# A change to a kernel

A Trainium2 kernel in Tile for eight cores. Each change is traced through the code before it is run; then its result is given, and at the end why.

## The inputs

From the reference program:

~~~python
kernel_name = 'mk_decoder_preln_d1_seqx_r4_de38f0'
~~~

The reference program's inputs, by name, type and shape, before any split over the cores:

~~~text
x: bfloat16 [2, 1024, 256]
ctx_768: bfloat16 [2, 64, 192]
L0_attn_Wq: bfloat16 [256, 256]
L0_attn_Wk: bfloat16 [256, 256]
L0_attn_Wv: bfloat16 [256, 256]
L0_attn_Wo: bfloat16 [256, 256]
L0_attn_W_down_kv: bfloat16 [256, 64]
L0_attn_W_up_k: bfloat16 [64, 256]
L0_attn_W_up_v: bfloat16 [64, 256]
L0_xattn_q_w: bfloat16 [256, 256]
L0_xattn_q_b: bfloat16 [256]
L0_xattn_kv_w: bfloat16 [192, 512]
L0_xattn_kv_b: bfloat16 [512]
L0_xattn_proj_w: bfloat16 [256, 256]
L0_xattn_proj_b: bfloat16 [256]
L0_ffn_Wr: bfloat16 [256, 16]
L0_ffn_Wg: bfloat16 [16, 256, 128]
L0_ffn_Wu: bfloat16 [16, 256, 128]
L0_ffn_Wd: bfloat16 [16, 128, 256]
L0_ffn_Sg: bfloat16 [256, 256]
L0_ffn_Su: bfloat16 [256, 256]
L0_ffn_Sd: bfloat16 [256, 256]
~~~

## The kernel

This version passes the check below.

~~~python
import ml_dtypes
import numpy as np
import concourse.bass as bass
from concourse import mybir
from concourse.libnrt import PhysicalAddress, get_dma_mask_from_physical, logical_to_physical_core_id
ACT = mybir.ActivationFunctionType
ALU = mybir.AluOpType
AX = mybir.AxisListType
F32 = mybir.dt.float32
BF = mybir.dt.bfloat16
F16 = mybir.dt.float16
U32 = mybir.dt.uint32
RATE = 0.01 * 0.01
SHIFT = 30.0
EPS = 1e-5
def input_shard_spec():
    return {"x": ("core_a", None, None), "ctx_768": ("core_a", None, None)}
def _tables():
    j = np.arange(1024, dtype=np.float64)
    f = np.zeros((4, 128, 1160), np.float64)
    for r in range(4):
        up = (j + 256 * r < 1024).astype(np.float64)
        up[:256] = 1.0
        plus = up * np.exp(-RATE * j)
        minus = (1 - up) * np.exp(RATE * (j - 1024))
        cols = np.r_[0:256, 392:1160]
        f[r, :64, cols] = plus[:, None]
        f[r, 64:, cols] = minus[:, None]
        f[r, 64:, 256:384] = np.exp(RATE * j[:128])
        f[r, :, 384:392] = (1.0 / (plus + minus)).reshape(8, 128).T
    i = np.arange(256, dtype=np.float64)
    sg = np.exp(RATE * np.stack([i, -i])) / 16.0
    g = np.repeat(sg, 64, axis=0)
    k = np.arange(128)
    small = np.zeros((128, 154))
    small[:, 0:128] = np.minimum(1.0, np.exp(2 * RATE * (k[:, None] - k[None, :])))
    small[k, 128 + k // 16] = 1
    small[k, 136 + k // 64] = 1
    small[:, 138:154] = np.arange(16)
    sel = np.zeros((128, 8, 2, 64))
    for h in range(16):
        sel[h, h // 2, h % 2, :] = -1
    f32 = lambda a, *s: np.ascontiguousarray(a.reshape(*s), dtype=np.float32)
    return (
        f32(f, 512, 1160),
        f32(g, 128, 256),
        f32(small, 128, 154),
        np.ascontiguousarray(sel.reshape(128, 1024)).astype(ml_dtypes.bfloat16),
        np.eye(128, dtype=np.float16),
        np.eye(128).astype(ml_dtypes.bfloat16),
    )
def kernel(tc, ins, outs):
    nc = tc.nc
    out = outs[0]
    V, S, G, T, SP = nc.vector, nc.scalar, nc.gpsimd, nc.tensor, nc.sync
    ftab, gtab, stab, selt, idt, idbt = [
        nc.inline_tensor(a, name=f"tab{n}") for n, a in enumerate(_tables())
    ]
    from contextlib import ExitStack
    with ExitStack() as es:
        cp = es.enter_context(tc.tile_pool(name="const", bufs=1))
        wp = es.enter_context(tc.tile_pool(name="work", bufs=2))
        pp_ = es.enter_context(tc.tile_pool(name="probs", bufs=4))
        ps_s = es.enter_context(tc.tile_pool(name="ps_s", bufs=2, space=bass.MemoryType.PSUM))
        ps_o = es.enter_context(tc.tile_pool(name="ps_o", bufs=1, space=bass.MemoryType.PSUM))
        ps_m = es.enter_context(tc.tile_pool(name="ps_m", bufs=2, space=bass.MemoryType.PSUM))
        def ctile(shape, dt, name):
            return cp.tile(shape, dt, name=name, tag=name)
        def mps(shape, dt=F32):
            return ps_m.tile(shape, dt, name="mps", tag="mps")
        x = ins["x"]
        pid = SP.partition_id()
        r4 = SP.snap(pid % 4)
        xr = [ctile([128, 2, 256], BF, f"xr{p}") for p in range(4)]
        def load_x(p):
            SP.dma_start(
                out=xr[p][:],
                in_=x[0, bass.ds(((r4 + p) % 4) * 256, 256), :].rearrange("(t p) d -> p t d", p=128),
            )
        def load(eng, shape, src, name, dt=BF):
            t = ctile(shape, dt, name)
            eng.dma_start(out=t[:], in_=src)
            return t
        wupk = ctile([128, 256], BF, "wupk")
        wupv = ctile([128, 256], BF, "wupv")
        fac = ctile([128, 1160], F32, "fac")
        load_x(0)
        ident = load(S, [128, 128], idt[:, :], "ident", F16)
        S.dma_start(out=wupk[0:64, :], in_=ins["L0_attn_W_up_k"][:, :])
        wq = load(S, [128, 2, 256], ins["L0_attn_Wq"].rearrange("(p j) n -> p j n", j=2), "wq")
        wk = load(S, [128, 2, 256], ins["L0_attn_Wk"].rearrange("(p j) n -> p j n", j=2), "wk")
        wv = load(S, [128, 2, 256], ins["L0_attn_Wv"].rearrange("(p j) n -> p j n", j=2), "wv")
        wd_ = load(S, [128, 2, 64], ins["L0_attn_W_down_kv"].rearrange("(m p) c -> p m c", p=128), "wdn")
        small = load(SP, [128, 154], stab[:, :], "small", F32)
        mt, mk, mv_, iota = small[:, 0:128], small[:, 128:136], small[:, 136:138], small[:, 138:154]
        gt = load(SP, [128, 256], gtab[:, :], "gt", F32)
        SP.dma_start(out=fac[:, 0:392], in_=ftab[bass.ds(r4 * 128, 128), 0:392])
        SP.dma_start(out=wupv[0:64, :], in_=ins["L0_attn_W_up_v"][:, :])
        SP.dma_start(out=wupv[64:128, :], in_=ins["L0_attn_W_up_v"][:, :])
        for p in range(1, 4):
            load_x(p)
        SP.dma_start(out=fac[:, 392:1160], in_=ftab[bass.ds(r4 * 128, 128), 392:1160])
        identb = load(SP, [128, 128], idbt[:, :], "identb", BF)
        ctx = load(SP, [64, 192], ins["ctx_768"][0], "ctx")
        kvw = ctile([128, 2, 512], BF, "kvw")
        SP.dma_start(out=kvw[:, 0, :], in_=ins["L0_xattn_kv_w"][0:128, :])
        SP.dma_start(out=kvw[0:64, 1, :], in_=ins["L0_xattn_kv_w"][128:192, :])
        brow = ctile([128, 4, 256], BF, "brow")
        wo = load(SP, [128, 2, 256], ins["L0_attn_Wo"].rearrange("(c p) n -> p c n", p=128), "wo")
        qw = load(SP, [128, 2, 256], ins["L0_xattn_q_w"].rearrange("(p j) n -> p j n", j=2), "qw")
        pw = load(SP, [128, 2, 256], ins["L0_xattn_proj_w"].rearrange("(c p) n -> p c n", p=128), "pw")
        sel = load(SP, [128, 8, 128], selt.rearrange("p (a b) -> p a b", a=8), "sel", BF)
        wr = load(SP, [128, 2, 16], ins["L0_ffn_Wr"].rearrange("(p j) e -> p j e", j=2), "wr")
        sgw = load(SP, [128, 2, 256], ins["L0_ffn_Sg"].rearrange("(p j) n -> p j n", j=2), "sgw")
        suw = load(SP, [128, 2, 256], ins["L0_ffn_Su"].rearrange("(p j) n -> p j n", j=2), "suw")
        sdw = load(SP, [128, 2, 256], ins["L0_ffn_Sd"].rearrange("(c p) n -> p c n", p=128), "sdw")
        wg, wu, wd = [], [], []
        for q in range(4):
            es4 = slice(4 * q, 4 * q + 4)
            wg.append(load(SP, [128, 4, 2, 128], ins["L0_ffn_Wg"][es4].rearrange("e (p j) n -> p e j n", j=2), f"wg{q}"))
            wu.append(load(SP, [128, 4, 2, 128], ins["L0_ffn_Wu"][es4].rearrange("e (p j) n -> p e j n", j=2), f"wu{q}"))
            wd.append(load(SP, [128, 4, 256], ins["L0_ffn_Wd"][es4].rearrange("e f n -> f e n"), f"wd{q}"))
        mhalf = ctile([128, 2], F32, "mhalf")
        V.memset(mhalf[:], -0.5)
        warm = ctile([128, 2], F32, "warm")
        V.memset(warm[:], 1.0)
        G.tensor_tensor(out=warm[:], in0=warm[:], in1=mhalf[:], op=ALU.pow)
        V.memset(wupk[64:128, :], 0.0)
        vaug = ctile([128, 8, 16, 17], F16, "vaug")
        V.memset(vaug[:, :, :, 16:17], 1.0)
        zer = ctile([128, 272], F16, "zer")
        V.memset(zer[:], 0.0)
        upT = mps([128, 2, 64])
        for c in range(2):
            T.matmul(upT[:, c, :], wupk[:, c * 128 : (c + 1) * 128], ident[:, 0:64])
        bd = ctile([128, 2, 8, 64], F16, "bd")
        for c in range(2):
            V.tensor_tensor(out=bd[:, c], in0=upT[:, c, :].unsqueeze(1).to_broadcast([128, 8, 64]), in1=mk.unsqueeze(2).to_broadcast([128, 8, 64]), op=ALU.mult)
        wqT = ctile([128, 2, 2, 128], F16, "wqT")
        tp = mps([128, 2, 2, 128])
        for c in range(2):
            for j in range(2):
                T.matmul(tp[:, c, j, :], wq[:, j, c * 128 : (c + 1) * 128], ident[:])
        S.copy(out=wqT[:], in_=tp[:])
        wkvT = ctile([128, 2, 2, 128], F16, "wkvT")
        tp = mps([128, 2, 2, 128])
        for m in range(2):
            for j in range(2):
                T.matmul(tp[:, m, j, :], wk[:, j, m * 128 : (m + 1) * 128], ident[:], start=True, stop=False)
                T.matmul(tp[:, m, j, :], wv[:, j, m * 128 : (m + 1) * 128], ident[:], start=False, stop=True)
        S.copy(out=wkvT[:], in_=tp[:])
        mq = ctile([128, 2, 2, 8, 2, 64], F16, "mq")
        for c in range(2):
            mp = ps_s.tile([128, 2, 512], F32, name="s", tag="s")
            for j in range(2):
                T.matmul(mp[:, j, :], wqT[:, c, j, :], bd[:, c].rearrange("p h c -> p (h c)"))
            for j in range(2):
                (V.tensor_copy if j else S.copy)(out=mq[:, j, c, :, 0, :], in_=mp[:, j, :].rearrange("p (h c) -> p h c", c=64))
                V.tensor_copy(out=mq[:, j, c, :, 1, :], in_=mq[:, j, c, :, 0, :])
        wkd = ctile([128, 2, 2, 64], F16, "wkd")
        wps = mps([128, 2, 64])
        for j in range(2):
            for m in range(2):
                T.matmul(wps[:, j, :], wkvT[:, m, j, :], wd_[:, m, :], start=(m == 0), stop=(m == 1))
        S.copy(out=wkd[:], in_=wps[:].unsqueeze(2).to_broadcast([128, 2, 2, 64]))
        def layernorm_T(src, n, eng, tag):
            st = wp.tile([128, n, 6], F32, name="st", tag="st" + tag)
            mv = wp.tile([128, n, 2], F32, name="mvv", tag="mvv" + tag)
            for i in range(n):
                V.bn_stats(out=st[:, i, :], in_=src[i])
            for i in range(n):
                V.bn_aggr(out=mv[:, i, :], in_=st[:, i, :])
            ve = wp.tile([128, n], F32, name="ve", tag="ve" + tag)
            V.tensor_scalar(out=ve[:], in0=mv[:, :, 1], scalar1=EPS, scalar2=None, op0=ALU.add)
            rs = wp.tile([128, n], F32, name="rs", tag="rs" + tag)
            G.tensor_tensor(out=rs[:], in0=ve[:], in1=mhalf[:, 0:n], op=ALU.pow)
            xh = wp.tile([128, n, 256], F16, name="xh", tag="xh" + tag)
            for i in range(n):
                V.tensor_scalar(out=xh[:, i, :], in0=src[i], scalar1=mv[:, i, 0:1], scalar2=rs[:, i : i + 1], op0=ALU.subtract, op1=ALU.mult)
            tp = mps([128, 2, n * 128], F16)
            for i in range(n):
                for j in range(2):
                    T.transpose(tp[:, j, i * 128 : (i + 1) * 128], xh[:, i, :].rearrange("p (d j) -> p j d", j=2)[:, j, :], ident[:])
            return tp
        xT = [ctile([128, 2, 256], F16, f"xT{p}") for p in range(4)]
        lat = [ctile([128, 256], F16, f"lat{p}") for p in range(4)]
        latb = ctile([128, 128], F16, "latb")
        qa = [ctile([128, 16, 128], F16, f"qa{t}") for t in range(2)]
        def make_q(t):
            for g in range(4):
                qp = mps([128, 4, 128])
                for hh in range(4):
                    h = 4 * g + hh
                    for j in range(2):
                        T.matmul(qp[:, hh, :], mq[:, j, h // 8, h % 8].rearrange("p a c -> p (a c)"), xT[0][:, j, t * 128 : (t + 1) * 128], start=(j == 0), stop=(j == 1))
                V.tensor_tensor(out=qa[t][:, 4 * g : 4 * g + 4, :], in0=qp[:], in1=gt[:, t * 128 : (t + 1) * 128].unsqueeze(1).to_broadcast([128, 4, 128]), op=ALU.mult)
        def make_kv(p):
            tp = layernorm_T([xr[p][:, 0, :], xr[p][:, 1, :]], 2, V, "a")
            if p == 0:
                S.copy(out=xT[p][:, 0, :], in_=tp[:, 0, :])
                V.tensor_copy(out=xT[p][:, 1, :], in_=tp[:, 1, :])
            else:
                V.tensor_copy(out=xT[p][:], in_=tp[:])
            lp = mps([128, 256])
            for j in range(2):
                T.matmul(lp[:], wkd[:, j].rearrange("p a c -> p (a c)"), xT[p][:, j, :], start=(j == 0), stop=(j == 1))
            c0 = 0 if p == 0 else 392 + (p - 1) * 256
            V.tensor_tensor(out=lat[p][:], in0=lp[:], in1=fac[:, c0 : c0 + 256], op=ALU.mult)
            if p == 0:
                make_q(0)
                V.tensor_tensor(out=latb[:], in0=lp[:, 0:128], in1=fac[:, 256:384], op=ALU.mult)
            vp = mps([128, 2, 256])
            for t in range(2):
                T.matmul(vp[:, t, :], lat[p][:, t * 128 : (t + 1) * 128], wupv[:])
            for t in range(2):
                kt = 2 * p + t
                V.tensor_scalar(out=vaug[:, kt, :, 0:16], in0=vp[:, t, :].rearrange("p (h d) -> p h d", d=16), scalar1=fac[:, 384 + kt : 385 + kt], scalar2=None, op0=ALU.mult)
        o_ps = {}
        def open_o(t):
            o = ps_o.tile([128, 16, 17], F32, name=f"o{t}", tag=f"o{t}")
            T.matmul(o[:].rearrange("p h d -> p (h d)"), zer[:, 0:128], zer[:], start=True, stop=False, skip_group_check=True)
            o_ps[t] = o
        def attn(t, kt, last):
            for half in range(2):
                s = ps_s.tile([128, 2, 512], F32, name="s", tag="s")
                for gi in range(2):
                    g = 2 * half + gi
                    lhs = latb[:] if (t == 1 and kt == 0) else lat[kt // 2][:, (kt % 2) * 128 : (kt % 2) * 128 + 128]
                    T.matmul(s[:, gi, :], lhs, qa[t][:, 4 * g : 4 * g + 4, :].rearrange("p h q -> p (h q)"))
                src = s[:].rearrange("p a n -> p (a n)")
                if kt == t:
                    sd = wp.tile([128, 1024], F32, name="sd", tag="sd")
                    V.tensor_tensor(out=sd[:].rearrange("p (h q) -> p h q", q=128), in0=s[:].rearrange("p a (h q) -> p (a h) q", q=128), in1=mt.unsqueeze(1).to_broadcast([128, 8, 128]), op=ALU.mult)
                    src = sd[:]
                pr = pp_.tile([128, 8, 128], BF, name="pr", tag="pr")
                S.activation(out=pr[:].rearrange("p h q -> p (h q)"), in_=src, func=ACT.Exp, bias=-SHIFT)
                for hh in range(8):
                    h = half * 8 + hh
                    T.matmul(o_ps[t][:, h, :], pr[:, hh, :], vaug[:, kt, h, :], start=False, stop=last, skip_group_check=True)
        def normalise(o, t, name):
            rl = wp.tile([128, 16], F32, name="rl", tag="rl")
            V.reciprocal(out=rl[:], in_=o[:, :, 16])
            on = wp.tile([128, 256], F16, name="on", tag="on")
            V.tensor_tensor(out=on[:].rearrange("p (h d) -> p h d", d=16), in0=o[:, :, 0:16], in1=rl[:].unsqueeze(2).to_broadcast([128, 16, 16]), op=ALU.mult)
            tp = mps([128, 2, 128], F16)
            for c in range(2):
                T.transpose(tp[:, c, :], on[:, c * 128 : (c + 1) * 128], ident[:])
            oT = wp.tile([128, 2, 128], F16, name="oT", tag="oT")
            V.tensor_copy(out=oT[:], in_=tp[:])
            return oT
        kbd = ctile([128, 2, 512], F16, "kbd")
        vbd = ctile([128, 8, 34], F16, "vbd")
        brow_ld = [(0, ins["L0_xattn_q_b"][:].unsqueeze(0)), (1, ins["L0_xattn_kv_b"][0:256].unsqueeze(0)), (2, ins["L0_xattn_kv_b"][256:512].unsqueeze(0)), (3, ins["L0_xattn_proj_b"][:].unsqueeze(0))]
        mpad = [ctile([128, 128], BF, f"mpad{t}") for t in range(2)]
        ones = ctile([128, 128], F16, "ones")
        cT = ctile([128, 2, 2, 64], BF, "cT")
        def more_consts():
            G.memset(kvw[64:128, 1, :], 0.0)
            G.memset(brow[:], 0.0)
            for i, src in brow_ld:
                SP.dma_start(out=brow[0:1, i, :], in_=src)
            G.memset(ones[:], 1.0)
            G.memset(cT[:], 0.0)
            for t in range(2):
                G.memset(mpad[t][:], 0.0)
        def cross_prep():
            ctp = mps([128, 2, 64], BF)
            T.transpose(ctp[:, 0, :], ctx[:, 0:128], identb[0:64, 0:64])
            T.transpose(ctp[0:64, 1, :], ctx[:, 128:192], identb[0:64, 0:64])
            V.tensor_copy(out=cT[:, 0, :, :], in_=ctp[:, 0, :].unsqueeze(1).to_broadcast([128, 2, 64]))
            V.tensor_copy(out=cT[0:64, 1, :, :], in_=ctp[0:64, 1, :].unsqueeze(1).to_broadcast([64, 2, 64]))
            for gg in range(2):
                kp = mps([128, 64])
                for c in range(2):
                    T.matmul(kp[:], kvw[:, c, gg * 128 : (gg + 1) * 128], cT[:, c, 0, :], start=(c == 0), stop=False)
                T.matmul(kp[:], brow[:, 1, gg * 128 : (gg + 1) * 128], ones[:, 0:64], start=False, stop=True)
                V.tensor_tensor(out=kbd[:, gg].rearrange("p (h k) -> p h k", k=64), in0=kp[:].unsqueeze(1).to_broadcast([128, 8, 64]), in1=mk.unsqueeze(2).to_broadcast([128, 8, 64]), op=ALU.mult)
            vp = mps([128, 256])
            for c in range(2):
                T.matmul(vp[:], cT[:, c].rearrange("p a k -> p (a k)"), kvw[:, c, 256:512], start=(c == 0), stop=False)
            T.matmul(vp[:], ones[:], brow[:, 2, :], start=False, stop=True)
            v5 = vbd[:].rearrange("p a (b d) -> p a b d", d=17)
            for b in range(2):
                V.tensor_scalar(out=v5[:, :, b, 0:16], in0=vp[:].rearrange("p (a b d) -> p a b d", b=2, d=16)[:, :, b, :], scalar1=mv_[:, b : b + 1], scalar2=None, op0=ALU.mult)
                V.tensor_copy(out=v5[:, :, b, 16:17], in_=mv_[:, b : b + 1].unsqueeze(1).to_broadcast([128, 8, 1]))
        x2 = [ctile([128, 256], F32, f"x2_{t}") for t in range(2)]
        xT3 = [ctile([128, 2, 128], F16, f"xT3_{t}") for t in range(2)]
        cw = [ctile([128, 16], F16, f"cw{t}") for t in range(2)]
        def chain(t):
            oT = normalise(o_ps[t], t, "a")
            ap = mps([128, 256])
            for c in range(2):
                T.matmul(ap[:], oT[:, c, :], wo[:, c, :], start=(c == 0), stop=(c == 1))
            x1 = wp.tile([128, 256], F32, name="x1", tag="x1")
            V.tensor_tensor(out=x1[:], in0=ap[:], in1=xr[0][:, t, :], op=ALU.add)
            tp = layernorm_T([x1[:]], 1, V, "b")
            x2T = wp.tile([128, 2, 128], F16, name="x2T", tag="x2T")
            V.tensor_copy(out=x2T[:], in_=tp[:])
            qp = mps([128, 2, 128])
            for gg in range(2):
                for j in range(2):
                    T.matmul(qp[:, gg, :], qw[:, j, gg * 128 : (gg + 1) * 128], x2T[:, j, :], start=(j == 0), stop=False)
                T.matmul(qp[:, gg, :], brow[:, 0, gg * 128 : (gg + 1) * 128], ones[:], start=False, stop=True)
            q2 = wp.tile([128, 2, 128], F16, name="q2", tag="q2")
            V.tensor_scalar(out=q2[:], in0=qp[:], scalar1=0.25, scalar2=None, op0=ALU.mult)
            for gg in range(2):
                sn = mps([128, 8, 64])
                T.matmul(sn[:].rearrange("p h k -> p (h k)"), q2[:, gg, :], kbd[:, gg, :])
                V.tensor_reduce(out=mpad[t][:, gg * 8 : gg * 8 + 8], in_=sn[:], axis=AX.X, op=ALU.max)
            mtp = mps([128, 128], BF)
            T.transpose(mtp[:], mpad[t][:], identb[:])
            mT = wp.tile([128, 128], BF, name="mT", tag="mT")
            V.tensor_copy(out=mT[:], in_=mtp[:])
            p2 = wp.tile([128, 8, 128], BF, name="p2", tag="p2")
            for gg in range(2):
                st = mps([128, 4, 128])
                for a in range(4):
                    T.matmul(st[:, a, :], kbd[:, gg, a * 128 : (a + 1) * 128], q2[:, gg, :], start=True, stop=False)
                    T.matmul(st[:, a, :], sel[:, gg * 4 + a, :], mT[:], start=False, stop=True)
                S.activation(out=p2[:, gg * 4 : gg * 4 + 4, :], in_=st[:], func=ACT.Exp)
            o2 = mps([128, 16, 17])
            for a in range(8):
                T.matmul(o2[:, 2 * a : 2 * a + 2, :].rearrange("p h d -> p (h d)"), p2[:, a, :], vbd[:, a, :])
            oT2 = normalise(o2, t, "b")
            pp = mps([128, 256])
            for c in range(2):
                T.matmul(pp[:], oT2[:, c, :], pw[:, c, :], start=(c == 0), stop=False)
            T.matmul(pp[:], ones[:], brow[:, 3, :], start=False, stop=True)
            V.tensor_tensor(out=x2[t][:], in0=pp[:], in1=x1[:], op=ALU.add)
            tp = layernorm_T([x2[t][:]], 1, V, "c")
            V.tensor_copy(out=xT3[t][:], in_=tp[:])
            rp = mps([128, 16])
            for j in range(2):
                T.matmul(rp[:], xT3[t][:, j, :], wr[:, j, :], start=(j == 0), stop=(j == 1))
            lg = wp.tile([128, 16], F32, name="lg", tag="lg")
            V.tensor_copy(out=lg[:], in_=rp[:])
            m8 = wp.tile([128, 8], F32, name="m8", tag="m8")
            V.max(out=m8[:], in_=lg[:])
            i8 = wp.tile([128, 8], U32, name="i8", tag="i8")
            V.max_index(out=i8[:], in_max=m8[:], in_values=lg[:])
            i8f = wp.tile([128, 2], F32, name="i8f", tag="i8f")
            V.tensor_copy(out=i8f[:], in_=i8[:, 0:2])
            nm = wp.tile([128, 1], F32, name="nm", tag="nm")
            V.tensor_scalar(out=nm[:], in0=m8[:, 0:1], scalar1=-1.0, scalar2=None, op0=ALU.mult)
            ex = wp.tile([128, 16], F32, name="ex", tag="ex")
            sm = wp.tile([128, 1], F32, name="sm", tag="sm")
            S.activation(out=ex[:], in_=lg[:], func=ACT.Exp, bias=nm[:], accum_out=sm[:])
            rsm = wp.tile([128, 1], F32, name="rsm", tag="rsm")
            V.reciprocal(out=rsm[:], in_=sm[:])
            s0 = wp.tile([128, 16], F32, name="s0", tag="s0")
            V.tensor_scalar(out=s0[:], in0=iota, scalar1=i8f[:, 0:1], scalar2=None, op0=ALU.is_equal)
            s1 = wp.tile([128, 16], F32, name="s1", tag="s1")
            V.scalar_tensor_tensor(out=s1[:], in0=iota, scalar=i8f[:, 1:2], in1=s0[:], op0=ALU.is_equal, op1=ALU.add)
            V.scalar_tensor_tensor(out=cw[t][:], in0=ex[:], scalar=rsm[:], in1=s1[:], op0=ALU.mult, op1=ALU.mult)
        ot = [ctile([128, 256], BF, f"ot{t}") for t in range(2)]
        cbs = [ctile([128, 16, 128], F16, f"cbs{t}") for t in range(2)]
        def cbcast(t):
            for grp in range(4):
                cb = mps([128, 4, 128])
                for e in range(4):
                    T.matmul(cb[:, e, :], cw[t][:, grp * 4 + e : grp * 4 + e + 1].to_broadcast([128, 128]), ident[:])
                (S.copy if t and grp % 2 else V.tensor_copy)(out=cbs[t][:, 4 * grp : 4 * grp + 4, :], in_=cb[:])
        def ffn(t):
            y = ps_o.tile([128, 256], F32, name=f"y{t}", tag=f"o{t}")
            nu = 0
            per = 4 if t else 2
            groups = [None] + [list(range(b, b + per)) for b in range(0, 16, per)]
            for grp in groups:
                n = 2 if grp is None else per
                if t:
                    gu = ps_s.tile([128, 2, 4, 128], F32, name="s", tag="s")[:, :, 0:n, :]
                else:
                    gu = mps([128, 2, n, 128])
                gp, up = gu[:, 0], gu[:, 1]
                for dst, wa, sa in ((gp, wg, sgw), (up, wu, suw)):
                    for e in range(n):
                        for j in range(2):
                            lhs = sa[:, j, e * 128 : (e + 1) * 128] if grp is None else wa[grp[e] // 4][:, grp[e] % 4, j, :]
                            T.matmul(dst[:, e, :], lhs, xT3[t][:, j, :], start=(j == 0), stop=(j == 1))
                th = wp.tile([128, n, 128], F16, name="th", tag="th")
                S.activation(out=th[:], in_=gp, func=ACT.Tanh, scale=0.5)
                h1 = wp.tile([128, n, 128], BF, name="h1", tag="h1")
                V.scalar_tensor_tensor(out=h1[:], in0=th[:], scalar=1.0, in1=gp, op0=ALU.add, op1=ALU.mult)
                us = wp.tile([128, n, 128], BF, name="us", tag="us")
                if grp is None or t:
                    S.activation(out=us[:], in_=up, func=ACT.Copy, scale=0.5)
                    if grp is not None:
                        uc = wp.tile([128, n, 128], BF, name="uc", tag="uc")
                        V.tensor_tensor(out=uc[:], in0=us[:], in1=cbs[t][:, grp[0] : grp[0] + n, :], op=ALU.mult)
                        us = uc
                else:
                    V.scalar_tensor_tensor(out=us[:], in0=up, scalar=0.5, in1=cbs[t][:, grp[0] : grp[0] + n, :], op0=ALU.mult, op1=ALU.mult)
                h2 = wp.tile([128, n, 128], BF, name="h2", tag="h2")
                (V if t else G).tensor_tensor(out=h2[:], in0=h1[:], in1=us[:], op=ALU.mult)
                for e in range(n):
                    rhs = sdw[:, e, :] if grp is None else wd[grp[e] // 4][:, grp[e] % 4, :]
                    T.matmul(y[:], h2[:, e, :], rhs, start=(nu == 0), stop=(nu == 17))
                    nu += 1
            V.tensor_tensor(out=ot[t][:], in0=y[:], in1=x2[t][:], op=ALU.add)
        every = [ctile([128, 8, 256], BF, f"every{t}") for t in range(2)]
        ov = out.rearrange("b (r t p) d -> p t (b r) d", t=2, p=128)
        def send(cc, t):
            recv = cc.sems[t]
            for arm in tc.SwitchCoreId([mybir.EngineType.Pool, mybir.EngineType.SP], n=512):
                me = arm.logical % 8
                if me == 0:
                    cc.wait_entry_barrier(synchronizes=[every[t][:]])
                    inc = 0
                    for r in range(1, 8):
                        ph = logical_to_physical_core_id(arm.logical + r, arm.node_id_4, trn_type="TRN2")
                        inc += bin(get_dma_mask_from_physical(ph, int(arm) % 128)).count("1")
                    SP.dma_start(out=ov[:, t, 0, :], in_=ot[t][:])
                    cc.wait_inc(recv, inc, acquire=[every[t][:]])
                    SP.dma_start(out=ov[:, t, 1:8, :], in_=every[t][:, 1:8, :])
                else:
                    ph = logical_to_physical_core_id(arm.logical - me, arm.node_id_4, trn_type="TRN2")
                    pa = PhysicalAddress.from_phys(ph, node_id=arm.node_id_4)
                    cc.remote_dma(
                        every[t][:, me, :], ot[t][:], remote_sem=recv, pid=pa.pnc, routing_id=pa.rid,
                        dma_engine_mask=get_dma_mask_from_physical(int(arm) % 128, ph),
                    )
        with tc.collective(replica_groups=[list(range(8))], shared_outs=[e[:] for e in every], sems=2) as cc:
            make_kv(0)
            open_o(0)
            for kt in (1, 0):
                attn(0, kt, False)
            more_consts()
            for p in range(1, 4):
                make_kv(p)
                for kt in (2 * p, 2 * p + 1):
                    attn(0, kt, kt == 7)
            make_q(1)
            cross_prep()
            chain(0)
            cbcast(0)
            ffn(0)
            open_o(1)
            for kt in range(8):
                attn(1, kt, kt == 7)
            chain(1)
            cbcast(1)
            ffn(1)
            send(cc, 0)
            send(cc, 1)
~~~

## The check

Each version is built for the chip and then run in the instruction-level simulator with its race detector on. The run must end, and the outputs must be finite and agree with the reference within bounds. A version can fail by a data race, a semaphore race, a deadlock, NaN or inf, wrong values, a read of memory that it has not written, or a refusal by the build. The simulator fills memory that was never written with NaN and refuses most reads of bytes that still belong to an earlier tile. Tile gives a tile its slot at its first write; tiles of one tag take their slots in the order in which the code first writes them, while other ready work may be reordered; a deadlock over slots is found when the kernel is built.

## Change 1, to the kernel above

~~~diff
--- before.py
+++ after.py
@@ -120,105 +120,139 @@
             wg.append(load(SP, [128, 4, 2, 128], ins["L0_ffn_Wg"][es4].rearrange("e (p j) n -> p e j n", j=2), f"wg{q}"))
             wu.append(load(SP, [128, 4, 2, 128], ins["L0_ffn_Wu"][es4].rearrange("e (p j) n -> p e j n", j=2), f"wu{q}"))
             wd.append(load(SP, [128, 4, 256], ins["L0_ffn_Wd"][es4].rearrange("e f n -> f e n"), f"wd{q}"))
+        PEN = mybir.EngineType
         mhalf = ctile([128, 2], F32, "mhalf")
         V.memset(mhalf[:], -0.5)
         warm = ctile([128, 2], F32, "warm")
         V.memset(warm[:], 1.0)
         G.tensor_tensor(out=warm[:], in0=warm[:], in1=mhalf[:], op=ALU.pow)
+        wact = ctile([128, 2], F32, "wact")
+        S.activation(out=wact[:], in_=mhalf[:], func=ACT.Exp)
         V.memset(wupk[64:128, :], 0.0)
+        zer = ctile([128, 512], F16, "zer")
+        V.memset(zer[:], 0.0)
         vaug = ctile([128, 8, 16, 17], F16, "vaug")
         V.memset(vaug[:, :, :, 16:17], 1.0)
-        zer = ctile([128, 272], F16, "zer")
-        V.memset(zer[:], 0.0)
-        upT = mps([128, 2, 64])
-        for c in range(2):
-            T.matmul(upT[:, c, :], wupk[:, c * 128 : (c + 1) * 128], ident[:, 0:64])
-        bd = ctile([128, 2, 8, 64], F16, "bd")
-        for c in range(2):
-            V.tensor_tensor(out=bd[:, c], in0=upT[:, c, :].unsqueeze(1).to_broadcast([128, 8, 64]), in1=mk.unsqueeze(2).to_broadcast([128, 8, 64]), op=ALU.mult)
-        wqT = ctile([128, 2, 2, 128], F16, "wqT")
-        tp = mps([128, 2, 2, 128])
-        for c in range(2):
+        def ln_stats(src, name):
+            st = wp.tile([128, 6], F32, name="st" + name, tag="st" + name)
+            mv = wp.tile([128, 2], F32, name="mvv" + name, tag="mvv" + name)
+            ve = wp.tile([128, 1], F32, name="ve" + name, tag="ve" + name)
+            rs = wp.tile([128, 1], F32, name="rs" + name, tag="rs" + name)
+            V.bn_stats(out=st[:], in_=src)
+            V.bn_aggr(out=mv[:], in_=st[:])
+            V.tensor_scalar(out=ve[:], in0=mv[:, 1:2], scalar1=EPS, scalar2=None, op0=ALU.add)
+            G.tensor_tensor(out=rs[:], in0=ve[:], in1=mhalf[:, 0:1], op=ALU.pow)
+            return mv, rs
+        def ln_apply(eng, src, mv, rs, name):
+            xh = wp.tile([128, 256], F16, name="xh" + name, tag="xh" + name)
+            eng.tensor_scalar(out=xh[:], in0=src, scalar1=mv[:, 0:1], scalar2=rs[:], op0=ALU.subtract, op1=ALU.mult)
+            return xh
+        def ln_T(tp, xh):
             for j in range(2):
-                T.matmul(tp[:, c, j, :], wq[:, j, c * 128 : (c + 1) * 128], ident[:])
-        S.copy(out=wqT[:], in_=tp[:])
-        wkvT = ctile([128, 2, 2, 128], F16, "wkvT")
-        tp = mps([128, 2, 2, 128])
-        for m in range(2):
-            for j in range(2):
-                T.matmul(tp[:, m, j, :], wk[:, j, m * 128 : (m + 1) * 128], ident[:], start=True, stop=False)
-                T.matmul(tp[:, m, j, :], wv[:, j, m * 128 : (m + 1) * 128], ident[:], start=False, stop=True)
-        S.copy(out=wkvT[:], in_=tp[:])
-        mq = ctile([128, 2, 2, 8, 2, 64], F16, "mq")
-        for c in range(2):
-            mp = ps_s.tile([128, 2, 512], F32, name="s", tag="s")
-            for j in range(2):
-                T.matmul(mp[:, j, :], wqT[:, c, j, :], bd[:, c].rearrange("p h c -> p (h c)"))
-            for j in range(2):
-                (V.tensor_copy if j else S.copy)(out=mq[:, j, c, :, 0, :], in_=mp[:, j, :].rearrange("p (h c) -> p h c", c=64))
-                V.tensor_copy(out=mq[:, j, c, :, 1, :], in_=mq[:, j, c, :, 0, :])
-        wkd = ctile([128, 2, 2, 64], F16, "wkd")
-        wps = mps([128, 2, 64])
-        for j in range(2):
-            for m in range(2):
-                T.matmul(wps[:, j, :], wkvT[:, m, j, :], wd_[:, m, :], start=(m == 0), stop=(m == 1))
-        S.copy(out=wkd[:], in_=wps[:].unsqueeze(2).to_broadcast([128, 2, 2, 64]))
-        def layernorm_T(src, n, eng, tag):
-            st = wp.tile([128, n, 6], F32, name="st", tag="st" + tag)
-            mv = wp.tile([128, n, 2], F32, name="mvv", tag="mvv" + tag)
-            for i in range(n):
-                V.bn_stats(out=st[:, i, :], in_=src[i])
-            for i in range(n):
-                V.bn_aggr(out=mv[:, i, :], in_=st[:, i, :])
-            ve = wp.tile([128, n], F32, name="ve", tag="ve" + tag)
-            V.tensor_scalar(out=ve[:], in0=mv[:, :, 1], scalar1=EPS, scalar2=None, op0=ALU.add)
-            rs = wp.tile([128, n], F32, name="rs", tag="rs" + tag)
-            G.tensor_tensor(out=rs[:], in0=ve[:], in1=mhalf[:, 0:n], op=ALU.pow)
-            xh = wp.tile([128, n, 256], F16, name="xh", tag="xh" + tag)
-            for i in range(n):
-                V.tensor_scalar(out=xh[:, i, :], in0=src[i], scalar1=mv[:, i, 0:1], scalar2=rs[:, i : i + 1], op0=ALU.subtract, op1=ALU.mult)
-            tp = mps([128, 2, n * 128], F16)
-            for i in range(n):
-                for j in range(2):
-                    T.transpose(tp[:, j, i * 128 : (i + 1) * 128], xh[:, i, :].rearrange("p (d j) -> p j d", j=2)[:, j, :], ident[:])
+                T.transpose(tp[:, j, :], xh[:].rearrange("p (d j) -> p j d", j=2)[:, j, :], ident[:])
+        def layernorm_T(src):
+            mv, rs = ln_stats(src, "c")
+            xh = ln_apply(V, src, mv, rs, "c")
+            tp = mps([128, 2, 128], F16)
+            ln_T(tp, xh)
             return tp
         xT = [ctile([128, 2, 256], F16, f"xT{p}") for p in range(4)]
         lat = [ctile([128, 256], F16, f"lat{p}") for p in range(4)]
         latb = ctile([128, 128], F16, "latb")
+        qT = [ctile([128, 2, 128], F16, f"qT{t}") for t in range(2)]
         qa = [ctile([128, 16, 128], F16, f"qa{t}") for t in range(2)]
-        def make_q(t):
-            for g in range(4):
-                qp = mps([128, 4, 128])
-                for hh in range(4):
-                    h = 4 * g + hh
-                    for j in range(2):
-                        T.matmul(qp[:, hh, :], mq[:, j, h // 8, h % 8].rearrange("p a c -> p (a c)"), xT[0][:, j, t * 128 : (t + 1) * 128], start=(j == 0), stop=(j == 1))
-                V.tensor_tensor(out=qa[t][:, 4 * g : 4 * g + 4, :], in0=qp[:], in1=gt[:, t * 128 : (t + 1) * 128].unsqueeze(1).to_broadcast([128, 4, 128]), op=ALU.mult)
-        def make_kv(p):
-            tp = layernorm_T([xr[p][:, 0, :], xr[p][:, 1, :]], 2, V, "a")
-            if p == 0:
-                S.copy(out=xT[p][:, 0, :], in_=tp[:, 0, :])
-                V.tensor_copy(out=xT[p][:, 1, :], in_=tp[:, 1, :])
-            else:
-                V.tensor_copy(out=xT[p][:], in_=tp[:])
-            lp = mps([128, 256])
+        bd = ctile([128, 2, 8, 2, 64], F16, "bd")
+        wkvT = ctile([128, 2, 2, 128], F16, "wkvT")
+        wkd = ctile([128, 2, 2, 64], F16, "wkd")
+        def q_proj(t):
+            qp = mps([128, 2, 128])
+            for c in range(2):
+                for j in range(2):
+                    T.matmul(qp[:, c, :], wq[:, j, c * 128 : (c + 1) * 128], xT[0][:, j, t * 128 : (t + 1) * 128], start=(j == 0), stop=(j == 1))
+            (V.tensor_copy if t else S.copy)(out=qT[t][:], in_=qp[:])
+        def q_absorb(t, g, pool=None):
+            qp = mps([128, 4, 128])
+            c = g // 2
+            for hh in range(4):
+                T.matmul(qp[:, hh, :], bd[:, c, 4 * (g % 2) + hh].rearrange("p a c -> p (a c)"), qT[t][:, c, :])
+            V.tensor_tensor(out=qa[t][:, 4 * g : 4 * g + 4, :], in0=qp[:], in1=gt[:, t * 128 : (t + 1) * 128].unsqueeze(1).to_broadcast([128, 4, 128]), op=ALU.mult)
+        def fcol(p):
+            return 0 if p == 0 else 392 + (p - 1) * 256
+        def lat_mm(p, cols, dup=False):
+            lo, hi = cols
+            lp = mps([128, hi - lo])
             for j in range(2):
-                T.matmul(lp[:], wkd[:, j].rearrange("p a c -> p (a c)"), xT[p][:, j, :], start=(j == 0), stop=(j == 1))
-            c0 = 0 if p == 0 else 392 + (p - 1) * 256
-            V.tensor_tensor(out=lat[p][:], in0=lp[:], in1=fac[:, c0 : c0 + 256], op=ALU.mult)
-            if p == 0:
-                make_q(0)
-                V.tensor_tensor(out=latb[:], in0=lp[:, 0:128], in1=fac[:, 256:384], op=ALU.mult)
+                T.matmul(lp[:], wkd[:, j].rearrange("p a c -> p (a c)"), xT[p][:, j, lo:hi], start=(j == 0), stop=(j == 1))
+            V.tensor_tensor(out=lat[p][:, lo:hi], in0=lp[:], in1=fac[:, fcol(p) + lo : fcol(p) + hi], op=ALU.mult)
+            if dup:
+                V.tensor_tensor(out=latb[:], in0=lp[:], in1=fac[:, 256:384], op=ALU.mult)
+        def v_up(p):
             vp = mps([128, 2, 256])
             for t in range(2):
                 T.matmul(vp[:, t, :], lat[p][:, t * 128 : (t + 1) * 128], wupv[:])
             for t in range(2):
                 kt = 2 * p + t
                 V.tensor_scalar(out=vaug[:, kt, :, 0:16], in0=vp[:, t, :].rearrange("p (h d) -> p h d", d=16), scalar1=fac[:, 384 + kt : 385 + kt], scalar2=None, op0=ALU.mult)
+        def prologue():
+            wtile = ps_s.tile([128, 2, 512], F32, name="s", tag="s")
+            for i in range(6):
+                T.matmul(wtile[:, i % 2, :], zer[:, 0:128], zer[:])
+            upT = mps([128, 2, 64])
+            for c in range(2):
+                T.matmul(upT[:, c, :], wupk[:, c * 128 : (c + 1) * 128], ident[:, 0:64])
+            def mkbd(c):
+                V.tensor_tensor(out=bd[:, c, :, 0, :], in0=upT[:, c, :].unsqueeze(1).to_broadcast([128, 8, 64]), in1=mk.unsqueeze(2).to_broadcast([128, 8, 64]), op=ALU.mult)
+                V.tensor_copy(out=bd[:, c, :, 1, :], in_=bd[:, c, :, 0, :])
+            mkbd(0)
+            tp = ps_s.tile([128, 2, 512], F32, name="s", tag="s")[:, 0].rearrange("p (m j d) -> p m j d", m=2, j=2)
+            for m in range(2):
+                for j in range(2):
+                    T.matmul(tp[:, m, j, :], wk[:, j, m * 128 : (m + 1) * 128], ident[:], start=True, stop=False)
+                    T.matmul(tp[:, m, j, :], wv[:, j, m * 128 : (m + 1) * 128], ident[:], start=False, stop=True)
+            S.copy(out=wkvT[:], in_=tp)
+            mv0, rs0 = ln_stats(xr[0][:, 0, :], "a0")
+            mv1, rs1 = ln_stats(xr[0][:, 1, :], "a1")
+            mkbd(1)
+            xh0 = ln_apply(V, xr[0][:, 0, :], mv0, rs0, "a0")
+            tp0 = mps([128, 2, 128], F16)
+            ln_T(tp0, xh0)
+            S.copy(out=xT[0][:, :, 0:128], in_=tp0[:])
+            wps = ps_s.tile([128, 2, 512], F32, name="s", tag="s")[:, 0, 0:128].rearrange("p (j c) -> p j c", j=2)
+            for j in range(2):
+                for m in range(2):
+                    T.matmul(wps[:, j, :], wkvT[:, m, j, :], wd_[:, m, :], start=(m == 0), stop=(m == 1))
+            S.copy(out=wkd[:], in_=wps.unsqueeze(2).to_broadcast([128, 2, 2, 64]))
+            xh1 = ln_apply(V, xr[0][:, 1, :], mv1, rs1, "a1")
+            q_proj(0)
+            tp1 = mps([128, 2, 128], F16)
+            ln_T(tp1, xh1)
+            V.tensor_copy(out=xT[0][:, :, 128:256], in_=tp1[:])
+            lat_mm(0, (128, 256))
+            s1 = ln_stats(xr[1][:, 0, :], "b0")
+            s2 = ln_stats(xr[1][:, 1, :], "b1")
+            q_absorb(0, 0)
+            q_absorb(0, 1)
+            xh2 = ln_apply(G, xr[1][:, 0, :], *s1, "b0")
+            xh3 = ln_apply(G, xr[1][:, 1, :], *s2, "b1")
+            q_absorb(0, 2)
+            q_absorb(0, 3)
+            lat_mm(0, (0, 128), dup=True)
+            return xh2, xh3
+        def kv_rest(p, xhs, eng):
+            tp = mps([128, 2, 256], F16)
+            for i in range(2):
+                ln_T(tp[:, :, i * 128 : (i + 1) * 128], xhs[i])
+            eng(out=xT[p][:], in_=tp[:])
+            lat_mm(p, (0, 256))
+            v_up(p)
+        def make_kv(p):
+            st = [ln_stats(xr[p][:, i, :], f"b{i}") for i in range(2)]
+            xhs = [ln_apply(G, xr[p][:, i, :], *st[i], f"b{i}") for i in range(2)]
+            kv_rest(p, xhs, V.tensor_copy)
         o_ps = {}
         def open_o(t):
             o = ps_o.tile([128, 16, 17], F32, name=f"o{t}", tag=f"o{t}")
-            T.matmul(o[:].rearrange("p h d -> p (h d)"), zer[:, 0:128], zer[:], start=True, stop=False, skip_group_check=True)
+            T.matmul(o[:].rearrange("p h d -> p (h d)"), zer[:, 0:128], zer[:, 0:272], start=True, stop=False, skip_group_check=True)
             o_ps[t] = o
         def attn(t, kt, last):
             for half in range(2):
@@ -293,7 +327,7 @@
                 T.matmul(ap[:], oT[:, c, :], wo[:, c, :], start=(c == 0), stop=(c == 1))
             x1 = wp.tile([128, 256], F32, name="x1", tag="x1")
             V.tensor_tensor(out=x1[:], in0=ap[:], in1=xr[0][:, t, :], op=ALU.add)
-            tp = layernorm_T([x1[:]], 1, V, "b")
+            tp = layernorm_T(x1[:])
             x2T = wp.tile([128, 2, 128], F16, name="x2T", tag="x2T")
             V.tensor_copy(out=x2T[:], in_=tp[:])
             qp = mps([128, 2, 128])
@@ -327,7 +361,7 @@
                 T.matmul(pp[:], oT2[:, c, :], pw[:, c, :], start=(c == 0), stop=False)
             T.matmul(pp[:], ones[:], brow[:, 3, :], start=False, stop=True)
             V.tensor_tensor(out=x2[t][:], in0=pp[:], in1=x1[:], op=ALU.add)
-            tp = layernorm_T([x2[t][:]], 1, V, "c")
+            tp = layernorm_T(x2[t][:])
             V.tensor_copy(out=xT3[t][:], in_=tp[:])
             rp = mps([128, 16])
             for j in range(2):
@@ -359,18 +393,15 @@
                 cb = mps([128, 4, 128])
                 for e in range(4):
                     T.matmul(cb[:, e, :], cw[t][:, grp * 4 + e : grp * 4 + e + 1].to_broadcast([128, 128]), ident[:])
-                (S.copy if t and grp % 2 else V.tensor_copy)(out=cbs[t][:, 4 * grp : 4 * grp + 4, :], in_=cb[:])
+                (S.copy if t == 0 or grp % 2 else V.tensor_copy)(out=cbs[t][:, 4 * grp : 4 * grp + 4, :], in_=cb[:])
         def ffn(t):
             y = ps_o.tile([128, 256], F32, name=f"y{t}", tag=f"o{t}")
             nu = 0
-            per = 4 if t else 2
+            per = 4
             groups = [None] + [list(range(b, b + per)) for b in range(0, 16, per)]
             for grp in groups:
                 n = 2 if grp is None else per
-                if t:
-                    gu = ps_s.tile([128, 2, 4, 128], F32, name="s", tag="s")[:, :, 0:n, :]
-                else:
-                    gu = mps([128, 2, n, 128])
+                gu = ps_s.tile([128, 2, 4, 128], F32, name="s", tag="s")[:, :, 0:n, :]
                 gp, up = gu[:, 0], gu[:, 1]
                 for dst, wa, sa in ((gp, wg, sgw), (up, wu, suw)):
                     for e in range(n):
@@ -382,14 +413,12 @@
                 h1 = wp.tile([128, n, 128], BF, name="h1", tag="h1")
                 V.scalar_tensor_tensor(out=h1[:], in0=th[:], scalar=1.0, in1=gp, op0=ALU.add, op1=ALU.mult)
                 us = wp.tile([128, n, 128], BF, name="us", tag="us")
-                if grp is None or t:
+                if True:
                     S.activation(out=us[:], in_=up, func=ACT.Copy, scale=0.5)
                     if grp is not None:
                         uc = wp.tile([128, n, 128], BF, name="uc", tag="uc")
-                        V.tensor_tensor(out=uc[:], in0=us[:], in1=cbs[t][:, grp[0] : grp[0] + n, :], op=ALU.mult)
+                        (V if t else G).tensor_tensor(out=uc[:], in0=us[:], in1=cbs[t][:, grp[0] : grp[0] + n, :], op=ALU.mult)
                         us = uc
-                else:
-                    V.scalar_tensor_tensor(out=us[:], in0=up, scalar=0.5, in1=cbs[t][:, grp[0] : grp[0] + n, :], op0=ALU.mult, op1=ALU.mult)
                 h2 = wp.tile([128, n, 128], BF, name="h2", tag="h2")
                 (V if t else G).tensor_tensor(out=h2[:], in0=h1[:], in1=us[:], op=ALU.mult)
                 for e in range(n):
@@ -400,6 +429,7 @@
         every = [ctile([128, 8, 256], BF, f"every{t}") for t in range(2)]
         ov = out.rearrange("b (r t p) d -> p t (b r) d", t=2, p=128)
         def send(cc, t):
+            S.dma_start(out=ov[:, t, 0, :], in_=ot[t][:])
             recv = cc.sems[t]
             for arm in tc.SwitchCoreId([mybir.EngineType.Pool, mybir.EngineType.SP], n=512):
                 me = arm.logical % 8
@@ -409,7 +439,6 @@
                     for r in range(1, 8):
                         ph = logical_to_physical_core_id(arm.logical + r, arm.node_id_4, trn_type="TRN2")
                         inc += bin(get_dma_mask_from_physical(ph, int(arm) % 128)).count("1")
-                    SP.dma_start(out=ov[:, t, 0, :], in_=ot[t][:])
                     cc.wait_inc(recv, inc, acquire=[every[t][:]])
                     SP.dma_start(out=ov[:, t, 1:8, :], in_=every[t][:, 1:8, :])
                 else:
@@ -420,25 +449,32 @@
                         dma_engine_mask=get_dma_mask_from_physical(int(arm) % 128, ph),
                     )
         with tc.collective(replica_groups=[list(range(8))], shared_outs=[e[:] for e in every], sems=2) as cc:
-            make_kv(0)
-            open_o(0)
-            for kt in (1, 0):
+            with tc.manual_schedule(engines={PEN.DVE, PEN.Activation, PEN.PE, PEN.Pool}):
+                xhs = prologue()
+                open_o(0)
+                attn(0, 1, False)
+                kv_rest(1, xhs, S.copy)
+                v_up(0)
+            for kt in (2, 3, 0):
                 attn(0, kt, False)
             more_consts()
-            for p in range(1, 4):
+            for p in range(2, 4):
                 make_kv(p)
                 for kt in (2 * p, 2 * p + 1):
                     attn(0, kt, kt == 7)
-            make_q(1)
+                if p == 2:
+                    q_proj(1)
+                    for g in range(4):
+                        q_absorb(1, g)
             cross_prep()
             chain(0)
             cbcast(0)
-            ffn(0)
             open_o(1)
             for kt in range(8):
                 attn(1, kt, kt == 7)
             chain(1)
             cbcast(1)
+            ffn(0)
             ffn(1)
             send(cc, 0)
             send(cc, 1)
~~~

### Trace

1. The diff, hunk by hunk.
 - Preamble: adds `wact`, widens `zer` to 512 columns, replaces `mq`/`wqT` by a duplicated `bd` [128,2,8,2,64] and `qT`, and splits the layernorm into `ln_stats`/`ln_apply`/`ln_T` with new work tags.
 - `make_q` becomes `q_proj` and `q_absorb`; `make_kv` splits into `lat_mm`, `v_up`, `kv_rest`; `prologue` is new. Tags touched: `mps` (2 slots), `s` (2 slots).
 - `open_o`: `zer[:, 0:272]`.
 - `chain`: single-source `layernorm_T`, tag "c" used twice.
 - `cbcast`, `ffn`: more copies on Scalar, `per = 4` for both t, `gu` always on tag `s`, `uc` on Pool for t = 0.
 - `send`: the row-0 store moves before the arms, on the Scalar queue, for every core.
 - Main order: a `manual_schedule` block, key tiles in the order 1, 2, 3, 0, 4..7, and `ffn(0)` moved after `cbcast(1)`.

2. Space. PSUM: `ps_s` is 2 slots of 4 KiB, four banks; `ps_o` has tags `o0` and `o1`, two banks; `ps_m` has two. The total is eight, unchanged. In SBUF `bd` grows to 4 KiB per partition while `mq` (8 KiB) and `wqT` (1 KiB) go, so growth is small.

3. Query algebra. Formerly `mq` was Wq times `bd`, applied to xT. Now `qT[t][:, c, :]` is Wq chunk c applied to xT[0], contracted over j with `start=(j == 0)`, then `bd[:, c, 4*(g%2)+hh]` is the stationary operand with c = g // 2. For g = 3, hh = 3: c = 1 and index 7, head 15, matching h // 8 = 1, h % 8 = 7. The duplicate half `bd[:, c, :, 1, :]` gives the 128 output partitions. The heads agree.

4. Could the fixed order deadlock on `mps`? First writes run `upT`, `tp0`, `qp`, `tp1`, `lp`, then four absorb tiles and a last `lp`. `qp` needs `upT` freed by `mkbd(1)`, which stands on Vector before `xh0`. `tp1` needs `tp0` freed by `S.copy(out=xT[0][:, :, 0:128]...)`, before any Scalar work that needs `tp1`. `lp` needs `qp` freed by the copy to `qT[0]`, on Scalar, or `tp1` freed by the Vector copy to xT, for which its own data already waits. The first absorb tile needs `tp1` freed by the Vector copy to xT; the second needs `lp` freed by the `lat[0]` multiply. Each reader stands ahead of the dependent on its own engine, so no cycle forms.

5. Tag `s`: `wtile`, `tp`, `wps`, then attention. `wtile` has no reader, but its accessors are six matmuls on the tensor queue before the third tile. `tp` is freed by the copy to `wkvT`, which precedes the `wps` matmuls by data. This also progresses.

6. New operands. `ln_apply(G, ...)` reads `xr`, `mv`, `rs`, all SBUF, and writes SBUF; Pool touches no PSUM. In `ffn(0)` Pool's `uc` reads `us` and `cbs`, both SBUF, and `h2` reads SBUF too. `wact` reads `mhalf` after its memset.

7. Are the halves of `lat[0]` complete before use? `lat_mm(0, (128, 256))` writes columns 128:256 and `lat_mm(0, (0, 128), dup=True)` writes 0:128 and `latb`. `attn(0, 1)` takes `lat[0][:, 128:256]` and `qa[0]`, filled by four `q_absorb(0, g)`. These score operands exist.

8. What of the value operand? `attn` still ends in `T.matmul(o_ps[t][:, h, :], pr[:, hh, :], vaug[:, kt, h, :], ...)`. For t = 0, kt = 1 it reads `vaug[:, 1, h, 0:17]` for h = 0..15. Writers of `vaug` are the memset of column 16 only and `v_up(p)`, which writes `vaug[:, 2p+t, :, 0:16]`. So tile 1 comes only from `v_up(0)`.

9. Where is `v_up(0)` called? `prologue` has no call of it. The block reads:
 `open_o(0)`, `attn(0, 1, False)`, `kv_rest(1, xhs, S.copy)`, `v_up(0)`.
 `kv_rest(1)` calls `v_up(1)`, writing tiles 2 and 3. So the sixteen matmuls of `attn(0, 1)` are traced before any writer of `vaug[:, 1, :, 0:16]`. In the former code `make_kv(0)` wrote tiles 0 and 1 before the first `attn`; that producer was moved past the first consumer.

10. Can scheduling rescue it? Dependencies come from the traced access order: the later `v_up(0)` write is a write after that read, so it is held behind the matmuls. The listed engines also run in the written order inside the block. Sixteen of seventeen columns per head are therefore unwritten fp16 at the read, filled with NaN. The memset on column 16 gives the tile its slot; `vaug` is a tile of the `const` pool with a tag of its own, so no earlier tile's ownership enters.

11. The other key tiles: 2 and 3 follow `kv_rest(1)`, 0 follows `v_up(0)`, 4..7 follow their `make_kv`. Later `attn(1, 1)` reads the filled tile 1. Only the first read is early, but its NaN product would be added into `o_ps[0]` and stay there.

12. The rest. `ffn(0)` after `chain(1)` takes tag `o0`, freed by `normalise(o_ps[0])`; `xT3`, `x2` and `cbs` are constants per t, so the move holds data. The row-0 store on all cores reads `ot[t]` after its add; whether other cores' `out` is private is not printed.

13. Weighing: the early read of `vaug[:, 1, :, 0:16]` is certain on every schedule and comes near the start. No build cycle or illegal operand was found ahead of it. NaN in the outputs would be the consequence, but the unwritten read is met first. The forecast is a failure by a read of memory never written.

Verdict before the run: it reads memory that it has not written, or goes out of bounds (chance of passing: 3 in 100).

### Result

The version read memory that it had not written, or went out of bounds.

~~~text
concourse.bass_interp.WorkerFailure: Worker process crashed during simulation: 1 (exit code 1), 2 (exit code 1), 3 (exit code 1), 4 (exit code 1), 5 (exit code 1), 6 (exit code 1), 7 (exit code 1), 8 (exit code 1)
Worker 1 raised RuntimeError: Attempt to read data for sbuf tensor vaug_202 (id: 48) accessed memory that's partially uninitialized
(The other workers' errors are in this exception's `raised`, and on stderr.)
~~~

## Trying a fix

Step 9 found this fault. The partially uninitialized `vaug_202` in worker 1's error is `vaug`: columns 0:16 of tile 1 are unwritten when `attn(0, 1, False)` reads them. `v_up(0)` must precede that call, and its inputs `lat[0]`, `wupv` and `fac` are ready after `prologue()`.

~~~diff
--- before.py
+++ after.py
@@ -453,7 +453,7 @@
                 xhs = prologue()
                 open_o(0)
+                v_up(0)
                 attn(0, 1, False)
                 kv_rest(1, xhs, S.copy)
-                v_up(0)
             for kt in (2, 3, 0):
                 attn(0, kt, False)
~~~

Both halves of `lat[0]` are written before `v_up(0)`, which now fills `vaug` tiles 0 and 1 ahead of their first reader. Its `vp` reuses the `mps` slot freed by the last absorb multiply, already ahead on Vector, so the fixed order makes no cycle. No tile is added. The remaining risk is a hidden fault later, in the moved `ffn(0)` or in the row-0 store that every core now issues. Chance of passing: 85 in 100.

The patched version passed the check.

The pass confirms that the cure is `v_up(0)` ahead of `attn(0, 1, False)`, and that neither the moved `ffn(0)` nor the row-0 store fails the check; the patched version was not run on a chip. What it gives up is the chance of running `attn(0, 1, False)`'s score matmuls ahead of the value projection in the fixed tensor order. Splitting `attn` between scores and value matmuls would keep that.

## Why change 1 failed

The code's program order decides it: a write traced after a read cannot feed it, and the block's fixed order keeps it there.

The result on a chip could not be relied on either, though this was not run: the matmuls would multiply whatever SBUF held and accumulate it into `o_ps[0]`, so the attention output for t = 0 would be wrong unless those bytes happened to be the right ones.

The trace in hindsight. Steps 8 and 9 decided it, and both hold.

Step 4 lists the `mps` tiles as "`upT`, `tp0`, `qp`, `tp1`, `lp`, then four absorb tiles and a last `lp`", ten in all, which matches `prologue`. The patched version makes the `vp` of `v_up(0)` the eleventh, in the slot of the ninth. The "growth is small" of step 2 is false: per partition `bd` gains 2 KiB and the new `qT` tiles take 1 KiB, while the 9 KiB of `mq` and `wqT` go, so these tiles shrink.

Step 12 left open whether other cores' `out` is private; the patched version keeps that store unchanged, so the check accepts it. Steps 4 and 5 found no slot cycle; the failing version did build and reach simulation, which agrees.

To carry over. When a combined producer such as `make_kv` is split and its parts are reordered, inside a fixed schedule or outside one, list for each consumer every operand's writer and check that its call stands first, the value operand as well as the scores.
